# A change to a kernel

A Trainium2 kernel in raw Bass. Each change is traced through the code before it is run; then its result is given, and at the end why.

## The inputs

From the reference program:

~~~python
kernel_name = 'mk_vit_tower_d2_tok_img1024_r4_897436'
~~~

The reference program's inputs, by name, type and shape:

~~~text
x: float32 [32, 3, 96, 96]
L0_tok_W_lin: float32 [256, 768]
L0_tok_b_lin: float32 [256]
L0_tok_class_token: float32 [1, 1, 256]
L0_tok_position_embeddings: float32 [1, 37, 256]
L0_attn_cond_in_W: float32 [256, 128]
L0_attn_rot_theta: float32 [64]
L0_attn_cond_norm_w: float32 [128]
L0_attn_delta_W: float32 [128, 784]
L0_attn_qkv_ramp_logit: float32 [3, 256]
L0_attn_beta_ramp_logit: float32 [16]
L0_attn_ctrl_W: float32 [256, 1056]
L0_attn_ctrl_b: float32 [1056]
L0_attn_q_conv_w: float32 [256, 4]
L0_attn_k_conv_w: float32 [256, 4]
L0_attn_v_conv_w: float32 [256, 4]
L0_attn_out_norm_w: float32 [16]
L0_attn_out_proj_W: float32 [256, 256]
L0_attn_out_proj_b: float32 [256]
L0_ffn_w1: float32 [1024, 256]
L0_ffn_conv_w: float32 [1024, 1, 3]
L0_ffn_conv_b: float32 [1024]
L0_ffn_w2: float32 [256, 1024]
L1_attn_Wq: float32 [16, 16, 256]
L1_attn_bq: float32 [16, 16]
L1_attn_Wk: float32 [16, 16, 256]
L1_attn_bk: float32 [16, 16]
L1_attn_Wv: float32 [16, 16, 256]
L1_attn_bv: float32 [16, 16]
L1_ffn_gate_w: float32 [32, 256]
L1_ffn_gate_bias: float32 [32]
L1_ffn_w_gate: float32 [32, 128, 256]
L1_ffn_w_up: float32 [32, 128, 256]
L1_ffn_w_down: float32 [32, 256, 128]
L1_ffn_sh_gate: float32 [256, 256]
L1_ffn_sh_up: float32 [256, 256]
L1_ffn_sh_down: float32 [256, 256]
~~~

## The kernel

This version passes the check below. Parts that the changes do not touch are left out, as marked.

~~~python
from contextlib import ExitStack
import numpy as np
import concourse.bass as bass
from concourse import mybir
F32, F16, BF16 = mybir.dt.float32, mybir.dt.float16, mybir.dt.bfloat16
ALU = mybir.AluOpType
ACT = mybir.ActivationFunctionType
AX = mybir.AxisListType.X
B, S, D, H = 32, 37, 256, 16
DH = D // H
T = B * S
NP = S - 1
FK = 3 * 16 * 16 // 128
NCH = 4
BC = B // NCH
CH = BC * S
HG, HJ = 4, 4
BW = 128
HID = 1024
FC = HID // 128
NE, NX = 32, 34
NT = (T + 127) // 128
TP = NT * 128
LAST = T - (NT - 1) * 128
BP = B // 2
HALF = T // 2
HT = (HALF + 127) // 128
LEAD = 6
MAGIC = 12582912.0
NEG = -1.0e30
WS = 256.0
AS = 16.0
TWO_PI_HI, TWO_PI_LO = 6.28125, 0.0019353071795864769
SMALL = {}
# ... lines 35 to 39 left out
NSMALL = _at
EVENTS = (
# ... lines 42 to 45 left out
    + ["wlinh", "wlinl", "xth", "xtl", "condh", "condl", "ctrlh", "ctrll", "dwh", "dwl", "wouth", "woutl", "wqkh",
       "wqkl", "gwh", "gwl"]
    + [f"ln{i}_{k}" for i in range(1, 5) for k in ("sq", "rec", "xh", "xl")]
    + ["states", "csq", "crec", "chh", "chl", "dbh", "dbl"]
    + ["conv", "post", "qksq", "qkrec", "kqh", "kql", "vh", "vl"]
    + ["decay", "km", "rload", "u", "bcopy", "ucopy", "later", "added", "prodq", "o", "qcol", "qadded", "ocopy", "oread",
       "osq", "oms", "ors", "on", "ogh", "ogl"]
    + ["wsum", "wq", "xabs", "am1", "mx1_tok", "xq", "fy", "fconv", "sil", "fabs", "am2", "mx2_tok", "scaled", "hq", "taps"]
    + ["pad1", "qk1h", "v1h", "v_one"]
    + [f"qk_out{n}" for n in range(4)] + ["qs0", "qs1", "v3"]
    + ["att_s", "att_max", "att_e", "att_p", "att_hi", "att_lo", "att_t", "att_pa", "att_pb", "att_o", "att_n"]
    + ["combine", "whi", "wsc", "wlo", "gu", "silu", "t1", "a", "ah", "al", "dn", "res"]
)
def plan_tiles():
    place, count = {}, {"act": 0, "dve": 0, "oq": 0}
    def add(key, who):
        count[who] += 1
        place[key] = (len(place), who, count[who])
    def norm(name):
        for q in range(NCH):
            add((name, "m", q), "dve")
        add((name, "v"), "act")
        for q in range(NCH):
            add((name, "r", q), "dve")
# ... lines 70 to 111 left out
    def token_max(name):
        for n in range(3):
            add((name, "t", n), "dve")
        for n in range(3):
            add((name, "r", n), "act")
        for n in range(3):
            add((name, "m", n), "act")
# ... lines 119 to 144 left out
GROUPS = [(t, min(t + 8, S)) for t in range(0, S, 8)]
QGROUPS = [3, 4]
QROWS = GROUPS[QGROUPS[0]][0]
OPARTS = [0, QROWS, S]
QWIDE = 64 * (S - QROWS)
RING, QRING = 3, 3
def q_until(s_):
    if s_ >= 24:
        return min(s_ + 1, 18 + ((s_ - 23) * 19 + 12) // 13)
    return max(0, 9 * (s_ - 3) // 10)
def later_ops(s_):
    g = s_ // 8 + 1
    n = len(GROUPS)
    if g == n:
        return []
    return [(g, g + 1), (g + 1, n)] if s_ + 1 == GROUPS[g][0] and g + 1 < n else [(g, n)]
def finals(s_):
    return s_ - s_ // 8
FORDER = [("f1", 0)] + [x for f in range(1, FC, 2) for x in
                        [("f1", f)] + ([("f1", f + 1)] if f + 1 < FC else []) + [("fc", f)]]
SCALED = (2, 4, 6)
LOW_AT = [3, 5, 7, 9, 11, 13]
VT = (B + 2) // 3
def v_rows(n):
    return min(3 * S, T - 6 * S * n), min(2, VT - 2 * n)
UNITS = [(c, n) for c in range(2) for n in range(BP // 2)]
KK = 3 * DH
PROBE = {"s1": ("op", 1, NCH - 1), "s2": ("f2", 1, NCH - 1), "s3": ("OT", 7)}
ASPLIT = [6, 6, 5, 5, 5, 5]
ASTART = [sum(ASPLIT[:i]) for i in range(len(ASPLIT))]
def tower(nc, a, out, probe=None):
    place = plan_tiles()
    order = list(place)
    with ExitStack() as ctx:
        def sb(name, shape, dt=F32):
            return ctx.enter_context(nc.sbuf_tensor(name, shape, dt))
        def sem(name):
            return ctx.enter_context(nc.semaphore(name))
        ev = {name: sem(name) for name in EVENTS}
# ... lines 184 to 186 left out
        psum = ctx.enter_context(nc.psum_tensor("psum", [128, 8, 512], F32))
        banks = [psum[:, i] for i in range(8)]
        router_bank = {("lg",): 7, **{("hR", n): n % 3 for n in range(5)}, **{("cT", n): 7 for n in range(3)}}
        def bank(key):
            return banks[router_bank[key] if key in router_bank else place[key][0] % 8]
        def who(key):
            return place[key][1]
        def nth(key):
            return place[key][2]
        def full(eng, key):
            eng.wait_ge(filled[who(key)], nth(key))
        hT = sb("hT", [128, 2, T])
        xh = sb("xh", [128, 2, TP], F16)
        xl = sb("xl", [128, 2, TP], F16)
        ident = sb("ident", [128, 128])
        identh = sb("identh", [128, 128], F16)
# ... lines 203 to 210 left out
        ARENA = 44800
        arena = sb("arena", [128, ARENA])
        def carve(at, *shape, dt=F32, parts=128):
            n = int(np.prod(shape))
            words = n if dt == F32 else (n + 1) // 2
            assert at + words <= ARENA, (at, words)
            v = arena[0:parts, at:at + words]
            if dt != F32:
                v = v.bitcast(dt)
            names = "abcde"[:len(shape)]
            return v.rearrange(f"p ({' '.join(names)}) -> p {' '.join(names)}",
                               **{k: s for k, s in zip(names[1:], shape[1:])}) if len(shape) > 1 else v
        def sm(name, i=0, rows=slice(0, 128)):
            return small[rows, SMALL[name][0] + i:SMALL[name][0] + i + 1]
        def after(eng, key):
            eng.wait_ge(emptied[who(key)], nth(key))
        def cols(q, n=CH):
            return slice(q * n, (q + 1) * n)
        def seq(v):
            return v.rearrange("p (b s) -> p b s", s=S)
# ... lines 231 to 236 left out
        LN_AT = 34100
# ... lines 238 to 279 left out
        AB = carve(19100, HJ, 2, S, S)
        bvt = carve(12032, S, HJ, DH)
        ASB = carve(0, 2, S, 128, parts=74)
        KM = carve(30052, 2, B, 2, S, dt=F16)
        KML = carve(9472, 2, B, 2, S, dt=F16)
# ... lines 285 to 313 left out
        ft = carve(33964, T)
        fab = carve(33964, 2, T)
        wqk_raw = carve(0, 3, 2, D)
        wqkh = carve(1536, 3, 2, D, dt=F16)
        wqkl = carve(2304, 3, 2, D, dt=F16)
        q1h = carve(4608, 2, T, dt=F16)
        q1l = carve(5792, 2, T, dt=F16)
        k1h = carve(6976, 2, T, dt=F16)
        k1l = carve(8160, 2, T, dt=F16)
        qs = carve(12064, 8, T, dt=F16, parts=2 * KK)
        ks = carve(16800, 8, 2, T, dt=F16, parts=2 * KK)
        v3 = carve(26272, B, H, DH + 1, dt=F16, parts=3 * S)
        o1 = carve(30624, BP, H, DH)
        vt = carve(30624, 2, VT, H, DH + 1, dt=F16, parts=3 * S)
        e_ = carve(34720, 3, 2 * 8, S)
        p3 = carve(36496, 3, 2 * 8, 3, S, dt=F16)
        pt = carve(40736, 2, 2 * 8, 101, dt=F16)
        pmax = carve(42352, 2, 2 * 8)
        orec = carve(42384, 2, 2 * 8)
        identb = carve(44428, 128, dt=BF16)
        causalb = carve(44492, S + 1, dt=BF16)[:, 0:S]
        qk_dram = nc.dram_tensor("qk", [2, 2, D, T], F16).ap()
        W = carve(0, NX // 2, 2, 2, 3 * D, dt=F16)
        wraw = carve(39200, 2, 3 * D)
        cb_ = carve(27648, 2, HALF)
        sg = carve(29424, HALF)
        t1 = carve(30016, HALF)
        ah = carve(30608, 2, HALF, dt=F16)
        al = carve(31200, 2, HALF, dt=F16)
        htok = carve(31792, NT, D)
        LG = 34352
# ... lines 345 to 355 left out
        wtot = carve(LG + 3600, 2, NT)
        res = carve(LG, HT, D)
        cT = carve(38016, T, parts=32)
        gwr = carve(44060, 2, NE)
        gwh = carve(44124, 2, NE, dt=F16)
        gwl = carve(44156, 2, NE, dt=F16)
        gbias = carve(44188, NE)
        lower = carve(44220, 8, 8)
        PT_BANK, O_BANK = 4, 6
        def s_banks(k):
            return psum[:, 2 * (k % 2):2 * (k % 2) + 2, 0:8 * S]
        def pt_bank(x):
            return banks[PT_BANK + x][0:3 * S].bitcast(F16)[:, 0:8 * 102].rearrange("p (h t) -> p h t", t=102)[:, :, 0:101]
        def o_bank(k):
            return banks[O_BANK + k % 2][:, 0:16 * (DH + 1)].rearrange("p (x v) -> p x v", v=DH + 1)
        comb_dram = nc.dram_tensor("comb", [NE // 2, 2, 2, HALF], F32).ap()
        def added_by(s_, g):
            return sum(len(GROUPS) - 1 - x // 8 for x in range(s_)) + g - s_ // 8
        def row(s_, n=1):
            g = s_ // 8
            return bank(("R", g))[:, 64 * (s_ - 8 * g):64 * (s_ - 8 * g + n)]
        def column(eng, dst, kind, s_, t0, t1, u):
            w = t1 - t0
            a_ = AB[:, :, kind, t0:t1, s_].rearrange("p j t -> p t j").unsqueeze(3).to_broadcast([128, w, HJ, DH])
            u = u.unsqueeze(1).to_broadcast([128, w, HJ, DH])
            return eng.tensor_tensor(dst[:, 0:w * HJ * DH].rearrange("p (t j v) -> p t j v", j=HJ, v=DH), a_, u,
                                     ALU.mult)
        block = ctx.enter_context(nc.Block())
        GATE_UP, ACC = 3, 0
        out_rows = out.rearrange("b s d -> (b s) d")
        def half_tiles(hf):
            return [(i, hf * HALF + 128 * i, min(128, HALF - 128 * i)) for i in range(HT)]
        def moe_sp(sp):
            def weights(i, s_):
                sp.dma_start(wraw[:, s_], a["wmoe"][i, s_]).then_inc(ev[f"wraw{s_}"], 16)
            def combine(hf, i, s_):
                sp.dma_start(cb_[:, s_], comb_dram[i - 1, s_, hf:hf + 1].partition_broadcast(128)).then_inc(
                    ev[f"comb{s_}"], 16)
            for e in range(2, LEAD + 2):
                sp.wait_ge(ev["wlo"], e - 1)
                weights(e // 2, e % 2)
            after(sp, ("cT", 2))
            sp.dma_start(comb_dram.rearrange("i s h t -> (i s) (h t)"), cT).then_inc(ev["comb_out"], 16)
            sp.wait_ge(ev["comb_out"], 16)
            for s_ in range(2):
                combine(0, 1, s_)
            for s_ in range(2):
                sp.wait_ge(ev["wlo"], s_ + LEAD + 1)
                weights((LEAD + 2) // 2, s_)
            for hf in range(2):
                base = NX * hf
                if hf == 0:
                    with sp.Fori(1, (NX - LEAD - 2) // 2) as i:
                        for s_ in range(2):
                            sp.wait_ge(ev["t1"], i * 2 + (s_ + 1))
                            combine(hf, i + 1, s_)
                            sp.wait_ge(ev["wlo"], i * 2 + (s_ + LEAD + 1))
                            weights(i + (LEAD + 2) // 2, s_)
                    first = (NX - LEAD - 2) // 2
                else:
                    first = 1
                with sp.Fori(first, NX // 2 - 1) as i:
                    for s_ in range(2):
                        sp.wait_ge(ev["t1"], i * 2 + (base + s_ + 1))
                        combine(hf, i + 1, s_)
                if hf == 0:
                    for s_ in range(2):
                        sp.wait_ge(ev["t1"], NX - 1 + s_)
                        combine(1, 1, s_)
                sp.wait_ge(ev["res"], hf + 1)
                sp.dma_start(out_rows[hf * HALF:hf * HALF + 512].rearrange("(i p) d -> p i d", p=128),
                             res[:, 0:4]).then_inc(ev["stored"], 16)
                sp.dma_start(out_rows[hf * HALF + 512:(hf + 1) * HALF], res[0:HALF - 512, 4]).then_inc(
                    ev["stored"], 16)
            sp.wait_ge(ev["stored"], 64)
        def moe_pool(pool):
            def low(i, s_):
                return pool.tensor_tensor(W[:, i, s_, 1], wraw[:, s_], W[:, i, s_, 0], ALU.subtract)
            with pool.Fori(LEAD // 2, NX // 2) as i:
                for s_ in range(2):
                    pool.wait_ge(ev["wsc"], i * 2 + (s_ + 1))
                    low(i, s_).then_inc(ev["wlo"], 1)
        def weight_high(act, i, s_, count):
            act.wait_ge(ev[f"wraw{s_}"], count)
            act.activation(W[:, i, s_, 0], wraw[:, s_], ACT.Copy, scale=WS).then_inc(ev["whi"], 1)
            act.activation(wraw[:, s_], wraw[:, s_], ACT.Copy, scale=WS).then_inc(ev["wsc"], 1)
# ... lines 442 to 455 left out
            def turn(e2, s_, first, loop):
                act.wait_ge(ev["gu"], e2 + (s_ + 1))
                if not first or s_:
                    act.wait_ge(ev["a"], e2 + s_)
                act.activation(sg.rearrange("p (c t) -> p c t", c=2), psum[:, GATE_UP:GATE_UP + 2, 0:CH], ACT.Silu,
                               scale=1.0 / WS).then_inc(ev["silu"], 1)
                if not first:
                    act.wait_ge(ev["dn"], e2 + (s_ - 1))
                act.wait_ge(ev["a"], e2 + (s_ + 1))
                act.activation(ah[:, s_], t1, ACT.Copy).then_inc(ev["ah"], 1)
            def combine_rows():
                for n in range(3):
                    w = min(512, T - 512 * n)
                    full(act, ("cT", n))
                    act.activation(cT[:, 512 * n:512 * n + w], bank(("cT", n))[0:32, 0:w], ACT.Copy).then_inc(emptied["act"], 1)
                    after(act, ("cT", n))
# ... lines 472 to 492 left out
            def gated(e2, s_):
                dve.wait_ge(ev["silu"], e2 + (s_ + 1))
                dve.wait_ge(ev["t1"], e2 + (s_ + 1))
                dve.tensor_tensor(t1, t1, sg, ALU.mult).then_inc(ev["a"], 1)
            def rest(e2, s_, first=False):
                if not first:
                    dve.wait_ge(ev["dn"], e2 + (s_ - 1))
                dve.wait_ge(ev["ah"], e2 + (s_ + 1))
                dve.tensor_tensor(al[:, s_], t1, ah[:, s_], ALU.subtract).then_inc(ev["al"], 1)
            def shared(hf, s_):
                e2 = NX * hf
                dve.wait_ge(ev["gu"], e2 + (s_ + 1))
                if hf or s_:
                    dve.wait_ge(ev["al"], e2 + s_)
                dve.tensor_scalar(t1v, up, AS / WS, None, ALU.mult).then_inc(ev["t1"], 1)
                gated(e2, s_)
# ... lines 509 to 543 left out
            def turn(e2, s_, count):
                dve.wait_ge(ev["gu"], e2 + (s_ + 1))
                dve.wait_ge(ev[f"comb{s_}"], count)
                dve.wait_ge(ev["al"], e2 + s_)
                dve.tensor_tensor(t1v, up, cb_[:, s_].rearrange("p (c t) -> p c t", c=2), ALU.mult).then_inc(
                    ev["t1"], 1)
                gated(e2, s_)
                rest(e2, s_)
# ... lines 552 to 591 left out
            def combine_rows():
                pe.wait_ge(ev["combine"], 1)
                for n in range(3):
                    after(pe, ("cT", n - 1) if n else ("lg",))
                    bk = bank(("cT", n))
                    for i in range(4 * n, min(4 * n + 4, NT)):
                        w = min(128, T - 128 * i)
                        ins = pe.transpose(bk[0:32, 128 * (i % 4):128 * (i % 4) + w], wsel[0:w, i], ident[0:w, 0:w])
                    ins.then_inc(filled[who(("cT", n))], 1)
# ... lines 601 to 613 left out
            def down(hf, i, s_, e2, start=False, stop=False):
                pe.wait_ge(ev["al"], e2 + (s_ + 1))
                for t, _, m in half_tiles(0):
                    dst = psum[0:m, ACC + t // 2, (t % 2) * D:(t % 2) * D + D]
                    lo, hi = al[:, s_, 128 * t:128 * t + m], ah[:, s_, 128 * t:128 * t + m]
                    pe.matmul(dst, hi, W[:, i, s_, 0, 2 * D:3 * D], start=start and t % 2 == 0, stop=False, skip_group_check=True)
                    pe.matmul(dst, hi, W[:, i, s_, 1, 2 * D:3 * D], start=False, stop=False, skip_group_check=True)
                    ins = pe.matmul(dst, lo, W[:, i, s_, 0, 2 * D:3 * D], start=False, stop=stop, skip_group_check=True)
                ins.then_inc(ev["dn"], 1)
# ... lines 623 to 640 left out
        def _(sp):
            def load(dst, src, name):
                sp.dma_start(dst, src).then_inc(ev[name], 16)
            load(small[:], a["small"], "l_small")
            load(wlin, a["wlin"], "l_wlin")
# ... lines 646 to 656 left out
            after(sp, ("A", HJ - 1, 1, len(ASPLIT) - 1))
            load(w1raw, a["w1"], "l_w1")
            load(w2raw, a["w2"], "l_w1")
            after(sp, ("f2", 1, NCH - 1))
            load(wqk_raw, a["wqkv"], "l_wqkv")
            load(gwr, a["gate_w"], "l_gw")
            load(gbias, a["gate_bias"].partition_broadcast(128), "l_gw")
            for e in range(2):
                load(wraw[:, e], a["wmoe"][0, e], f"wraw{e}")
            for c in range(2):
                for i, hi, lo in ((1, k1h, k1l), (0, q1h, q1l)):
                    after(sp, ("qk1", i, c, NCH - 1))
                    for kind, x in enumerate((hi, lo)):
                        load(qk_dram[i, kind, 128 * c:128 * c + 128], x[:, c], f"qk_out{2 * c + i}")
                if c == 0:
                    sp.wait_ge(ev["pad1"], 1)
                for i in (1, 0):
                    sp.wait_ge(ev[f"qk_out{2 * c + i}"], 32)
                    for x in range(2):
                        for n, kind in enumerate((0, 1, 0) if i else (0, 0, 1)):
                            rows = qk_dram[i, kind].rearrange("(c p x d) t -> c x d p t", c=2, p=4, x=2)[c, x]
                            at = slice(KK * x + DH * n, KK * x + DH * n + DH)
                            load(ks[at, 4 * c:4 * c + 4, x] if i else qs[at, 4 * c:4 * c + 4], rows, f"qs{c}")
                if c == 0:
                    after(sp, ("v1", (VT + 1) // 2 - 1))
                    for n, kind in enumerate((0, 1, 0)):
                        for b in range(3):
                            m = (B - b + 2) // 3
                            for r, w in ((0, 32), (32, S - 32)):
                                load(v3[S * n + r:S * n + r + w, b:B:3].rearrange("p b h v -> p b (h v)"),
                                     vt[S * b + r:S * b + r + w, kind, 0:m].rearrange("p n h v -> p n (h v)"), "v3")
            if not probe:
                moe_sp(sp)
            if probe:
                after(sp, PROBE[probe])
                sp.dma_start(out, hT[:]).then_inc(ev["stored"], 16)
                sp.wait_ge(ev["stored"], 16)
        @block.gpsimd
        def _(pool):
            chain = [0]
            def link(ins, hold=True):
                chain[0] += 1
                ins.then_inc(own["pool"], 1)
                if hold:
                    pool.wait_ge(own["pool"], chain[0])
# ... lines 702 to 773 left out
                    else:
                        link(ins, hold=False)
            for i, f in enumerate(SCALED):
                if i == 0:
                    after(pool, ("mx2", "r", 2))
                pool.tensor_tensor(sil[:, f], sil[:, f], rcb, ALU.mult).then_inc(ev["scaled"], 1)
            after(pool, ("f2", 1, NCH - 1))
            link(pool.memset(vt[:, 0], 1.0))
            pool.memset(vt[:, 1], 0.0).then_inc(ev["v_one"], 1)
            pool.memset(ks, 0.0).then_inc(ev["pad1"], 1)
            for k in range(len(UNITS)):
                pool.wait_ge(ev["att_hi"], k + 1)
                pool.tensor_tensor(p3[0:101, k % 3, :, 2], e_[0:101, k % 3], p3[0:101, k % 3, :, 0],
                                   ALU.subtract).then_inc(ev["att_lo"], 1)
                if k in LOW_AT:
                    e = LOW_AT.index(k)
                    pool.wait_ge(ev["wsc"], e + 1)
                    pool.tensor_tensor(W[:, e // 2, e % 2, 1], wraw[:, e % 2], W[:, e // 2, e % 2, 0],
                                       ALU.subtract).then_inc(ev["wlo"], 1)
            moe_pool(pool)
        @block.scalar
        def _(act):
            chain = [0]
            def link(ins, hold=True):
                chain[0] += 1
                ins.then_inc(own["act"], 1)
                if hold:
                    act.wait_ge(own["act"], chain[0])
            def norm(name, split=True):
                for q in range(NCH):
                    after(act, (name, "m", q))
                    act.activation(sq[:, :, cols(q)], xc[:, :, cols(q)], ACT.Square).then_inc(ev[name + "_sq"], 1)
                full(act, (name, "v"))
                act.activation(sd, bank((name, "v"))[:, 0:CH], ACT.Sqrt, bias=eps[:, 0:1]).then_inc(emptied["act"], 1)
                for q in range(NCH):
                    after(act, (name, "r", q))
                    if split:
                        act.activation(xh[:, :, cols(q)], xc[:, :, cols(q)], ACT.Copy).then_inc(ev[name + "_xh"], 1)
            act.wait_ge(ev["l_wlin"], 16)
            act.activation(wlinh, wlin, ACT.Copy).then_inc(ev["wlinh"], 1)
            for q in range(NCH):
                act.wait_ge(ev[f"l_x{q}"], 16)
                n = BC * NP
                act.activation(xth[:, :, cols(q, n)], xraw[:, :, cols(q, n)], ACT.Copy).then_inc(ev["xth"], 1)
            act.wait_ge(ev["ang"], 1)
            act.activation(trig, angk, ACT.Sin).then_inc(ev["trig"], 1)
# ... lines 820 to 822 left out
            act.wait_ge(ev["l_cond"], 16)
            act.activation(condh, cond_raw, ACT.Copy).then_inc(ev["condh"], 1)
            act.wait_ge(ev["l_ctrl"], 16)
            act.activation(ctrlh, ctrl_raw, ACT.Copy).then_inc(ev["ctrlh"], 1)
            act.wait_ge(ev["dw"], 1)
            act.activation(dwh, delta_raw, ACT.Copy).then_inc(ev["dwh"], 1)
            act.wait_ge(ev["l_wout"], 16)
            act.activation(wouth, wout_raw, ACT.Copy).then_inc(ev["wouth"], 1)
            norm("ln1")
            for i, dst in ((0, rp), (1, rs_)):
                for q in range(NCH):
                    full(act, ("p", i, q))
                    act.activation(dst[:, cols(q)], bank(("p", i, q))[:, 0:CH], ACT.Copy).then_inc(emptied["act"], 1)
            for c in range(2):
                for q in range(NCH):
# ... lines 838 to 852 left out
            def through_silu(m):
                act.wait_ge(ev["conv"], m + 1)
                act.activation(post[:, m], acc[:, m % 2], ACT.Silu).then_inc(ev["post"], 1)
                act.wait_ge(ev["post"], m + 1)
                if m < 4:
                    act.activation(squares[:, m], post[:, m], ACT.Square).then_inc(ev["qksq"], 1)
                else:
                    act.activation(vh[:, m - 4], post[:, m], ACT.Copy).then_inc(ev["vh"], 1)
# ... lines 861 to 895 left out
            def weight_sums():
                for i, w in ((0, w1raw), (1, w2raw)):
                    act.wait_ge(ev["l_w1"], 32)
                    act.activation(wabs, w.rearrange("p a b -> p (a b)"), ACT.Abs,
                                   accum_out=wsum[:, i:i + 1]).then_inc(ev["wsum"], 1)
                    act.wait_ge(ev["wsum"], i + 1)
# ... lines 902 to 920 left out
            for q in range(NCH):
                act.activation(ogh[:, :, cols(q)], og[:, :, cols(q)], ACT.Copy).then_inc(ev["ogh"], 1)
            def token_max(name):
                for kind, dst in (("r", rcb), ("m", mxb)):
                    for n in range(3):
                        w = min(512, T - 512 * n)
                        full(act, (name, kind, n))
                        act.activation(dst[:, 512 * n:512 * n + w], bank((name, kind, n))[:, 0:w], ACT.Copy).then_inc(emptied["act"], 1)
            norm("ln2", split=False)
            act.activation(sq, xc, ACT.Abs).then_inc(ev["xabs"], 1)
# ... lines 931 to 952 left out
            act.wait_ge(ev["l_wqkv"], 16)
            act.activation(wqkh, wqk_raw, ACT.Copy).then_inc(ev["wqkh"], 1)
            act.wait_ge(ev["l_gw"], 32)
            act.activation(gwh, gwr, ACT.Copy).then_inc(ev["gwh"], 1)
            for c in range(2):
                for i, name, hi in ((1, "bk", k1h), (0, "bq", q1h)):
# ... lines 959 to 961 left out
                                       bias=sm(name, c)).then_inc(ev["qk1h"], 1)
                if c == 0:
                    act.wait_ge(ev["v_one"], 1)
                    for n in range((VT + 1) // 2):
                        full(act, ("v1", n))
                        m, w = v_rows(n)
                        act.activation(vt[0:m, 0, 2 * n:2 * n + w, :, 0:DH],
                                       bank(("v1", n))[0:m, 0:D * w].rearrange("p (i h v) -> p i h v", i=w, h=H),
                                       ACT.Copy).then_inc(ev["v1h"], 1)
            for k in range(len(UNITS) + 2):
                if k < len(UNITS):
                    act.wait_ge(ev["att_e"], k + 1)
                    act.activation(e_[0:101, k % 3], e_[0:101, k % 3], ACT.Exp, scale=DH ** -0.5).then_inc(ev["att_p"], 1)
                    act.wait_ge(ev["att_p"], k + 1)
                    if k >= 3:
                        act.wait_ge(ev["att_t"], 2 * (k - 2))
                    act.activation(p3[0:101, k % 3, :, 0:2], e_[0:101, k % 3].unsqueeze(2).to_broadcast([101, 16, 2, S]),
                                   ACT.Copy).then_inc(ev["att_hi"], 1)
                    if k in LOW_AT:
                        e = LOW_AT.index(k)
                        weight_high(act, e // 2, e % 2, 16 * (e // 2 + 1))
                x = k - 2
                if x >= 0:
                    act.wait_ge(ev["att_t"], 2 * x + 1)
                    if x >= 2:
                        act.wait_ge(ev["att_o"], x - 1)
                    act.activation(pt[0:3 * S, x % 2, 0:8], pt_bank(0), ACT.Copy).then_inc(ev["att_pa"], 1)
            norm("ln4")
            moe_act(act, link)
        @block.vector
        def _(dve):
            chain = [0]
            def link(ins, hold=True):
                chain[0] += 1
                ins.then_inc(own["dve"], 1)
                if hold:
                    dve.wait_ge(own["dve"], chain[0])
            def norm(name, split=True):
# ... lines 1000 to 1006 left out
                for q in range(NCH):
                    full(dve, (name, "r", q))
                    dve.tensor_tensor(xc[:, :, cols(q)], xc[:, :, cols(q)], bank((name, "r", q))[
                        :, 0:CH].unsqueeze(1).to_broadcast([128, 2, CH]), ALU.mult).then_inc(emptied["dve"], 1)
                    if q == NCH - 1:
                        after(dve, (name, "r", q))
# ... lines 1013 to 1020 left out
            def low_images(q):
                dve.wait_ge(ev["xth"], q + 1)
                dve.tensor_tensor(xtl[:, :, cols(q, n)], xraw[:, :, cols(q, n)], xth[:, :, cols(q, n)],
                                           ALU.subtract).then_inc(ev["xtl"], 1)
                dve.wait_ge(ev["xtl"], q + 1)
# ... lines 1026 to 1042 left out
            def tok_evac(q):
                for c in range(2):
                    full(dve, ("tok", c, q))
                    pc = small[:, pos0 + c * S + 1:pos0 + (c + 1) * S]
                    dve.tensor_tensor(seq(hT[:, c])[:, q * BC:(q + 1) * BC, 1:S],
                                              bank(("tok", c, q))[:, 0:n].rearrange("p (b s) -> p b s", s=NP),
                                              pc.unsqueeze(1).to_broadcast([128, BC, NP]), ALU.add).then_inc(emptied["dve"], 1)
                    after(dve, ("tok", c, q))
# ... lines 1051 to 1072 left out
            def by_pos(x):
                return x.unsqueeze(1).to_broadcast([128, B, S])
# ... lines 1075 to 1119 left out
            def low_qk(m):
                dve.wait_ge(ev["kqh"], m + 1)
                kq = 1 - m // 2
                dve.tensor_tensor(kql[:, m % 2, :, kq, :], seq(post[:, m]), kqh[:, m % 2, :, kq, :],
                                           ALU.subtract).then_inc(ev["kql"], 1)
# ... lines 1125 to 1169 left out
            def reduce_o(t):
                dve.wait_ge(ev["prodq"], t + 1)
                w = t + 1
                dve.tensor_reduce(o[:, t], prodq[:, t % 2, 0:HJ * DH * w].rearrange("p (j v s) -> p j v s", j=HJ, v=DH),
                                  AX, ALU.add).then_inc(ev["o"], 1)
# ... lines 1175 to 1203 left out
            def quantise():
                full(dve, ("ws",))
                dve.tensor_scalar(wsum[:, 2:4], bank(("ws",))[:, 0:2], 1.0 / HID, 1e-5, ALU.mult, ALU.max).then_inc(emptied["dve"], 1)
                after(dve, ("ws",))
                link(dve.reciprocal(wsum[:, 0:2], wsum[:, 2:4]))
                for i, (w, wq) in enumerate(((w1raw, w1q), (w2raw, w2q))):
                    flat = w.rearrange("p a b -> p (a b)")
                    link(dve.tensor_scalar(flat, flat, wsum[:, i:i + 1], MAGIC, ALU.mult, ALU.add))
                    link(dve.tensor_scalar(flat, flat, -MAGIC, 1.0, ALU.add, ALU.min))
                    dve.tensor_scalar(wq.rearrange("p a b -> p (a b)"), flat, -1.0, None, ALU.max).then_inc(ev["wq"], 1)
                    dve.wait_ge(ev["wq"], i + 1)
# ... lines 1215 to 1283 left out
            def largest(f):
                dve.wait_ge(ev["fabs"], f + 1)
                dve.tensor_tensor(am, fab[:, 0] if f == 0 else am, fab[:, f % 2], ALU.max).then_inc(ev["am2"], 1)
                dve.wait_ge(ev["am2"], f + 1)
# ... lines 1288 to 1335 left out
            for c in range(2):
                for i, name, hi, lo in ((1, "bk", k1h, k1l), (0, "bq", q1h, q1l)):
                    for q in range(NCH):
                        done += 1
                        dve.wait_ge(ev["qk1h"], done)
                        dve.scalar_tensor_tensor(lo[:, c, cols(q)], bank(("qk1", i, c, q))[:, 0:CH], sm(name, c),
                                                 hi[:, c, cols(q)], ALU.add, ALU.subtract).then_inc(emptied["dve"], 1)
                if c == 0:
                    for n in range((VT + 1) // 2):
                        m, w = v_rows(n)
                        dve.wait_ge(ev["v1h"], n + 1)
                        dve.tensor_tensor(vt[0:m, 1, 2 * n:2 * n + w, :, 0:DH],
                                          bank(("v1", n))[0:m, 0:D * w].rearrange("p (i h v) -> p i h v", i=w, h=H),
                                          vt[0:m, 0, 2 * n:2 * n + w, :, 0:DH], ALU.subtract).then_inc(emptied["dve"], 1)
            for k in range(len(UNITS) + 3):
                if k < len(UNITS):
                    dve.wait_ge(ev["att_s"], k + 1)
                    sc1 = s_banks(k)[0:101].rearrange("p i (h s) -> p i h s", s=S)
                    dve.tensor_reduce(pmax[0:101, k % 2].rearrange("p (i h) -> p i h", i=2), sc1, AX, ALU.max).then_inc(ev["att_max"], 1)
                    dve.wait_ge(ev["att_max"], k + 1)
                    if k >= 3:
                        dve.wait_ge(ev["att_lo"], k - 2)
                    dve.tensor_tensor(e_[0:101, k % 3].rearrange("p (i h) s -> p i h s", i=2), sc1,
                                      pmax[0:101, k % 2].rearrange("p (i h) -> p i h", i=2).unsqueeze(3).to_broadcast([101, 2, 8, S]),
                                      ALU.subtract).then_inc(ev["att_e"], 1)
                x = k - 2
                if 0 <= x < len(UNITS):
                    dve.wait_ge(ev["att_t"], 2 * x + 2)
                    if x >= 2:
                        dve.wait_ge(ev["att_o"], x - 1)
                    dve.tensor_copy(pt[0:3 * S, x % 2, 8:16], pt_bank(1)).then_inc(ev["att_pb"], 1)
                x = k - 3
                if x >= 0:
# ... lines 1369 to 1390 left out
        def _(pe):
            def fill(key):
                n = place[key][0]
                if n >= 8:
                    after(pe, order[n - 8])
                return banks[n % 8]
            def product(dst, wh, wl, mh, ml, start, stop):
                pe.matmul(dst, wh, mh, start=start, stop=False)
                pe.matmul(dst, wh, ml, start=False, stop=False)
                return pe.matmul(dst, wl, mh, start=False, stop=stop)
# ... lines 1401 to 1460 left out
            def control(ps, w, wd, q):
                for k in range(2):
                    product(ps, ctrlh[:, k, w], ctrll[:, k, w], xh[:, k, cols(q)], xl[:, k, cols(q)], k == 0, False)
                return product(ps, dwh[:, wd], dwl[:, wd], chh[:, cols(q)], chl[:, cols(q)], False, True)
# ... lines 1465 to 1623 left out
            for c in range(2):
                for i in (1, 0):
                    for q in range(NCH):
# ... lines 1627 to 1630 left out
                        for k in range(2):
                            ins = product(ps, wqkh[:, i, k, w], wqkl[:, i, k, w], xh[:, k, cols(q)], xl[:, k, cols(q)],
                                          k == 0, k == 1)
                        ins.then_inc(filled[who(("qk1", i, c, q))], 1)
                if c == 0:
                    for n in range((VT + 1) // 2):
                        bk = fill(("v1", n))
                        m = v_rows(n)[0]
                        for x in range(v_rows(n)[1]):
                            w = slice(3 * S * (2 * n + x), 3 * S * (2 * n + x) + m)
                            for k in range(2):
                                ins = product(bk[0:m, D * x:D * x + D], xh[:, k, w], xl[:, k, w], wqkh[:, 2, k],
                                              wqkl[:, 2, k], k == 0, k == 1)
                        ins.then_inc(filled[who(("v1", n))], 1)
            after(pe, ("qk1", 0, 1, NCH - 1))
            def scores(k):
                c, n = UNITS[k]
                if n == 0:
                    pe.wait_ge(ev[f"qs{c}"], 16 * 12)
                if k >= 2:
                    pe.wait_ge(ev["att_e"], k - 1)
                for i in range(2):
                    ps = s_banks(k)[:, i]
                    pe.matmul(ps[0:101], identb[0:101, 0:101], causalb[0:101].unsqueeze(1).to_broadcast([101, 8, S]),
                              start=True, stop=False, skip_group_check=True)
                    for par in range(2):
                        t0, m = (4 * n + 2 * i + par) * S, (64, S)[par]
                        for p in range(4):
                            ins = pe.matmul(ps[64 * par:64 * par + m, 2 * S * p:2 * S * p + 2 * S],
                                            qs[:, 4 * c + p, t0:t0 + m], ks[:, 4 * c + p, :, t0:t0 + S], start=False,
                                            stop=True, skip_group_check=True)
                ins.then_inc(ev["att_s"], 1)
            def turn_probs(k):
                pe.wait_ge(ev["att_lo"], k + 1)
                if k:
                    pe.wait_ge(ev["att_pa"], k)
                    pe.wait_ge(ev["att_pb"], k)
                for i in range(2):
                    for h in range(8):
                        ins = pe.transpose(pt_bank(i)[:, h], p3[0:101, k % 3, 8 * i + h].rearrange("p i s -> p (i s)"),
                                           identh[0:101, 0:101])
                    ins.then_inc(ev["att_t"], 1)
            def mix(k):
                c, n = UNITS[k]
                if k == 0:
                    pe.wait_ge(ev["v3"], 16 * 18)
                pe.wait_ge(ev["att_pa"], k + 1)
                pe.wait_ge(ev["att_pb"], k + 1)
                if k >= 2:
                    pe.wait_ge(ev["att_n"], k - 1)
                for i in range(2):
                    for bi in range(2):
                        m = (64, S)[bi]
                        for h in range(8):
                            ins = pe.matmul(o_bank(k)[64 * bi:64 * bi + m, 8 * i + h],
                                            pt[0:3 * S, k % 2, 8 * i + h, 64 * bi:64 * bi + m],
                                            v3[:, 4 * n + 2 * i + bi, 8 * c + h], start=True, stop=True)
                ins.then_inc(ev["att_o"], 1)
            for k in range(len(UNITS) + 3):
                if k < len(UNITS):
                    scores(k)
                if 0 <= k - 2 < len(UNITS):
                    turn_probs(k - 2)
                if k >= 3:
                    mix(k - 3)
            pe.wait_ge(ev["att_n"], len(UNITS))
            for n in range(8):
                bk = fill(("OT", n))
# ... lines 1699 to 1706 left out
def lay_out(i):
# ... lines 1708 to 1715 left out
    par = np.concatenate([np.arange(0, BW, 2), np.arange(1, BW, 2)])
# ... lines 1717 to 1723 left out
    halves = lambda w: np.stack([w[:128], w[128:]])
# ... lines 1725 to 1731 left out
    def put(name, v):
        s[:v.shape[0], SMALL[name][0]:SMALL[name][1]] = v
# ... lines 1734 to 1751 left out
    put("onw", np.tile(f["L0_attn_out_norm_w"], 128 // DH).reshape(128, 1))
    a["small"] = s
    return a
def kernel(**inputs):
    import concourse.bacc as _bacc
    from concourse.bass_utils import run_bass_kernel_spmd as _run
    nc = _bacc.Bacc("TRN2", target_bir_lowering=False, num_devices=1)
    arrays = {"in_" + n: v for n, v in lay_out(inputs).items()}
    a = {n[3:]: nc.dram_tensor(n, v.shape, mybir.dt.from_np(v.dtype), kind="ExternalInput").ap()
         for n, v in arrays.items()}
    out = nc.dram_tensor("out", (B, S, D), F32, kind="ExternalOutput").ap()
    tower(nc, a, out)
    r = _run(nc, [arrays], core_ids=[0])
    return r.results[0]["out"]
~~~

## The check

Each version is built for the chip and then run in the instruction-level simulator with its race detector on. The run must end, and the outputs must be finite and agree with the reference within bounds. A version can fail by a data race, a semaphore race, a deadlock, NaN or inf, wrong values, a read of memory that it has not written, or a refusal by the build. The simulator fills memory that was never written with NaN and refuses most reads of bytes that still belong to an earlier tile.

## Change 1, to the kernel above

~~~diff
--- before.py
+++ after.py
@@ -52,7 +52,7 @@
        "osq", "oms", "ors", "on", "ogh", "ogl"]
     + ["wsum", "wq", "xabs", "am1", "mx1_tok", "xq", "fy", "fconv", "sil", "fabs", "am2", "mx2_tok", "scaled", "hq", "taps"]
     + ["pad1", "qk1h", "v1h", "v_one"]
-    + [f"qk_out{n}" for n in range(4)] + ["qs0", "qs1", "v3"]
+    + ["v3", "turned", "turned_act", "turned_dve"]
     + ["att_s", "att_max", "att_e", "att_p", "att_hi", "att_lo", "att_t", "att_pa", "att_pb", "att_o", "att_n"]
     + ["combine", "whi", "wsc", "wlo", "gu", "silu", "t1", "a", "ah", "al", "dn", "res"]
 )
@@ -167,6 +167,12 @@
 VT = (B + 2) // 3
 def v_rows(n):
     return min(3 * S, T - 6 * S * n), min(2, VT - 2 * n)
+PICK = ((0, 0, 1), (0, 1, 0))
+TURNED = [(c, p, h, i) for c in range(2) for p in range(4) for h in range(2) for i in (1, 0)]
+def turner(t):
+    return ("dve", "act")[(t // 2 + t) % 2]
+def turned_by(who, t):
+    return sum(turner(x) == who for x in range(t + 1))
 UNITS = [(c, n) for c in range(2) for n in range(BP // 2)]
 KK = 3 * DH
 PROBE = {"s1": ("op", 1, NCH - 1), "s2": ("f2", 1, NCH - 1), "s3": ("OT", 7)}
@@ -320,8 +326,9 @@
         q1l = carve(5792, 2, T, dt=F16)
         k1h = carve(6976, 2, T, dt=F16)
         k1l = carve(8160, 2, T, dt=F16)
-        qs = carve(12064, 8, T, dt=F16, parts=2 * KK)
-        ks = carve(16800, 8, 2, T, dt=F16, parts=2 * KK)
+        qs = carve(12064, 8, T, dt=F16, parts=64 + KK)
+        ks = carve(16800, 8, T, dt=F16, parts=64 + KK)
+        picks = carve(9344, 2, 2, 4, 64 + KK, dt=F16)
         v3 = carve(26272, B, H, DH + 1, dt=F16, parts=3 * S)
         o1 = carve(30624, BP, H, DH)
         vt = carve(30624, 2, VT, H, DH + 1, dt=F16, parts=3 * S)
@@ -332,7 +339,6 @@
         orec = carve(42384, 2, 2 * 8)
         identb = carve(44428, 128, dt=BF16)
         causalb = carve(44492, S + 1, dt=BF16)[:, 0:S]
-        qk_dram = nc.dram_tensor("qk", [2, 2, D, T], F16).ap()
         W = carve(0, NX // 2, 2, 2, 3 * D, dt=F16)
         wraw = carve(39200, 2, 3 * D)
         cb_ = carve(27648, 2, HALF)
@@ -362,6 +368,19 @@
         gbias = carve(44188, NE)
         lower = carve(44220, 8, 8)
         PT_BANK, O_BANK = 4, 6
+        def stack(eng, name):
+            for t, (c, p, h, i) in enumerate(TURNED):
+                if turner(t) == name:
+                    eng.wait_ge(ev["turned"], t + 1)
+                    dst = (ks if i else qs)[:, 4 * c + p, 2 * CH * h:2 * CH * h + 2 * CH].rearrange("p (i t) -> p i t", i=2)
+                    src = psum[0:64 + KK, 2 * (t % 4):2 * (t % 4) + 2, 0:CH]
+                    if name == "act":
+                        eng.activation(dst, src, ACT.Copy).then_inc(ev["turned_act"], 1)
+                    else:
+                        eng.tensor_copy(dst, src).then_inc(ev["turned_dve"], 1)
+        def stacked(eng, t):
+            for name in ("act", "dve"):
+                eng.wait_ge(ev["turned_" + name], turned_by(name, t))
         def s_banks(k):
             return psum[:, 2 * (k % 2):2 * (k % 2) + 2, 0:8 * S]
         def pt_bank(x):
@@ -663,28 +682,13 @@
             load(gbias, a["gate_bias"].partition_broadcast(128), "l_gw")
             for e in range(2):
                 load(wraw[:, e], a["wmoe"][0, e], f"wraw{e}")
-            for c in range(2):
-                for i, hi, lo in ((1, k1h, k1l), (0, q1h, q1l)):
-                    after(sp, ("qk1", i, c, NCH - 1))
-                    for kind, x in enumerate((hi, lo)):
-                        load(qk_dram[i, kind, 128 * c:128 * c + 128], x[:, c], f"qk_out{2 * c + i}")
-                if c == 0:
-                    sp.wait_ge(ev["pad1"], 1)
-                for i in (1, 0):
-                    sp.wait_ge(ev[f"qk_out{2 * c + i}"], 32)
-                    for x in range(2):
-                        for n, kind in enumerate((0, 1, 0) if i else (0, 0, 1)):
-                            rows = qk_dram[i, kind].rearrange("(c p x d) t -> c x d p t", c=2, p=4, x=2)[c, x]
-                            at = slice(KK * x + DH * n, KK * x + DH * n + DH)
-                            load(ks[at, 4 * c:4 * c + 4, x] if i else qs[at, 4 * c:4 * c + 4], rows, f"qs{c}")
-                if c == 0:
-                    after(sp, ("v1", (VT + 1) // 2 - 1))
-                    for n, kind in enumerate((0, 1, 0)):
-                        for b in range(3):
-                            m = (B - b + 2) // 3
-                            for r, w in ((0, 32), (32, S - 32)):
-                                load(v3[S * n + r:S * n + r + w, b:B:3].rearrange("p b h v -> p b (h v)"),
-                                     vt[S * b + r:S * b + r + w, kind, 0:m].rearrange("p n h v -> p n (h v)"), "v3")
+            after(sp, ("v1", (VT + 1) // 2 - 1))
+            for n, kind in enumerate((0, 1, 0)):
+                for b in range(3):
+                    m = (B - b + 2) // 3
+                    for r, w in ((0, 32), (32, S - 32)):
+                        load(v3[S * n + r:S * n + r + w, b:B:3].rearrange("p b h v -> p b (h v)"),
+                             vt[S * b + r:S * b + r + w, kind, 0:m].rearrange("p n h v -> p n (h v)"), "v3")
             if not probe:
                 moe_sp(sp)
             if probe:
@@ -780,7 +784,16 @@
             after(pool, ("f2", 1, NCH - 1))
             link(pool.memset(vt[:, 0], 1.0))
             pool.memset(vt[:, 1], 0.0).then_inc(ev["v_one"], 1)
-            pool.memset(ks, 0.0).then_inc(ev["pad1"], 1)
+            link(pool.memset(picks, 0.0))
+            for pattern in range(2):
+                for n, kind in enumerate(PICK[pattern]):
+                    for x in range(2):
+                        ins = pool.tensor_copy(picks[:, pattern, kind, :, 64 * x + DH * n:64 * x + DH * n + DH],
+                                               identh[:].rearrange("p (i x d) -> p i x d", i=4, x=2)[:, :, x])
+                        if (pattern, n, x) == (1, 2, 1):
+                            ins.then_inc(ev["pad1"], 1)
+                        else:
+                            link(ins, hold=False)
             for k in range(len(UNITS)):
                 pool.wait_ge(ev["att_hi"], k + 1)
                 pool.tensor_tensor(p3[0:101, k % 3, :, 2], e_[0:101, k % 3], p3[0:101, k % 3, :, 0],
@@ -968,6 +981,7 @@
                         act.activation(vt[0:m, 0, 2 * n:2 * n + w, :, 0:DH],
                                        bank(("v1", n))[0:m, 0:D * w].rearrange("p (i h v) -> p i h v", i=w, h=H),
                                        ACT.Copy).then_inc(ev["v1h"], 1)
+            stack(act, "act")
             for k in range(len(UNITS) + 2):
                 if k < len(UNITS):
                     act.wait_ge(ev["att_e"], k + 1)
@@ -1347,6 +1361,7 @@
                         dve.tensor_tensor(vt[0:m, 1, 2 * n:2 * n + w, :, 0:DH],
                                           bank(("v1", n))[0:m, 0:D * w].rearrange("p (i h v) -> p i h v", i=w, h=H),
                                           vt[0:m, 0, 2 * n:2 * n + w, :, 0:DH], ALU.subtract).then_inc(emptied["dve"], 1)
+            stack(dve, "dve")
             for k in range(len(UNITS) + 3):
                 if k < len(UNITS):
                     dve.wait_ge(ev["att_s"], k + 1)
@@ -1642,26 +1657,44 @@
                                 ins = product(bk[0:m, D * x:D * x + D], xh[:, k, w], xl[:, k, w], wqkh[:, 2, k],
                                               wqkl[:, 2, k], k == 0, k == 1)
                         ins.then_inc(filled[who(("v1", n))], 1)
-            after(pe, ("qk1", 0, 1, NCH - 1))
+            halves = ((q1h, q1l), (k1h, k1l))
+            for t, (c, p, h, i) in enumerate(TURNED):
+                if t == 0:
+                    pe.wait_ge(ev["pad1"], 1)
+                    after(pe, ("qk1", 0, 1, NCH - 1))
+                if t >= 4:
+                    pe.wait_ge(ev["turned_" + turner(t - 4)], turned_by(turner(t - 4), t - 4))
+                for x in range(2):
+                    for kind in range(2):
+                        ins = pe.matmul(psum[0:64 + KK, 2 * (t % 4) + x, 0:CH], picks[:, i, kind, p],
+                                        halves[i][kind][:, c, cols(2 * h + x)], start=kind == 0, stop=kind == 1)
+                ins.then_inc(ev["turned"], 1)
             def scores(k):
                 c, n = UNITS[k]
-                if n == 0:
-                    pe.wait_ge(ev[f"qs{c}"], 16 * 12)
+                if k < 2:
+                    stacked(pe, len(TURNED) - 4 + k)
+                elif n == 0:
+                    stacked(pe, len(TURNED) - 1)
                 if k >= 2:
                     pe.wait_ge(ev["att_e"], k - 1)
+                for x in range(2):
+                    pe.matmul(s_banks(k)[0:101, x], identb[0:101, 0:101],
+                              causalb[0:101].unsqueeze(1).to_broadcast([101, 8, S]), start=True, stop=False,
+                              skip_group_check=True)
                 for i in range(2):
-                    ps = s_banks(k)[:, i]
-                    pe.matmul(ps[0:101], identb[0:101, 0:101], causalb[0:101].unsqueeze(1).to_broadcast([101, 8, S]),
-                              start=True, stop=False, skip_group_check=True)
                     for par in range(2):
                         t0, m = (4 * n + 2 * i + par) * S, (64, S)[par]
-                        for p in range(4):
-                            ins = pe.matmul(ps[64 * par:64 * par + m, 2 * S * p:2 * S * p + 2 * S],
-                                            qs[:, 4 * c + p, t0:t0 + m], ks[:, 4 * c + p, :, t0:t0 + S], start=False,
-                                            stop=True, skip_group_check=True)
+                        for h in range(8):
+                            rows = slice(64 * (h % 2), 64 * (h % 2) + KK)
+                            at = S * (4 * i + h // 2)
+                            ins = pe.matmul(s_banks(k)[64 * par:64 * par + m, h % 2, at:at + S],
+                                            qs[rows, 4 * c + h // 2, t0:t0 + m], ks[rows, 4 * c + h // 2, t0:t0 + S],
+                                            start=False, stop=True, skip_group_check=True)
                 ins.then_inc(ev["att_s"], 1)
             def turn_probs(k):
                 pe.wait_ge(ev["att_lo"], k + 1)
+                if k == 0:
+                    stacked(pe, len(TURNED) - 1)
                 if k:
                     pe.wait_ge(ev["att_pa"], k)
                     pe.wait_ge(ev["att_pb"], k)
@@ -1683,7 +1716,7 @@
                         m = (64, S)[bi]
                         for h in range(8):
                             ins = pe.matmul(o_bank(k)[64 * bi:64 * bi + m, 8 * i + h],
-                                            pt[0:3 * S, k % 2, 8 * i + h, 64 * bi:64 * bi + m],
+                                            pt[0:3 * S, k % 2, 8 * (h % 2) + 4 * i + h // 2, 64 * bi:64 * bi + m],
                                             v3[:, 4 * n + 2 * i + bi, 8 * c + h], start=True, stop=True)
                 ins.then_inc(ev["att_o"], 1)
             for k in range(len(UNITS) + 3):
~~~

### Trace

1. Hunks in order.
 - EVENTS: drops `qk_out0..3`, `qs0`, `qs1`; adds `turned`, `turned_act`, `turned_dve`.
 - Helpers: `PICK`, `TURNED` (2·4·2·2 = 32 entries), `turner`, `turned_by`.
 - Carves: `qs` and `ks` get 112 partitions, `ks` loses its pair dimension, `picks` appears at 9344; `qk_dram` goes.
 - `stack` and `stacked`: copies from PSUM bank pairs into `qs`/`ks`, and PE waits.
 - SP: the DRAM round trip goes; the `v3` loads stay.
 - Pool: `picks` is built in place of the `ks` memset, with `pad1` on the last copy.
 - ACT and DVE each call `stack`.
 - PE: selection matmuls, new `scores` layout, an extra wait in `turn_probs`, permuted `pt` index in `mix`.

2. Carves. T = 1184. `k1l` ends at 8160 + 1184 = 9344. `picks` holds 2·2·4·112 = 1792 fp16, 896 words: 9344 to 10240, below `qs` at 12064. `qs` takes 4736 words and ends at 16800, where `ks` starts; `ks` ends at 21536, below `v3` at 26272. `W` covers 0 to 24576 at 768 words per expert. Experts 0 to 5, written in attention, end at 4608, exactly where `q1h` starts. `picks` lies under experts 12 and 13; Pool's printed `moe_pool` comes after attention, and the ACT writes of those experts sit in `moe_act`, partly left out. No printed overlap of live data. What the FFN stage kept at 9344 to 10240 is left out; Pool writes there only after `after(pool, ("f2", 1, NCH - 1))`.

3. Pool. `link(pool.memset(picks, 0.0))` holds, so the zeros have landed before any copy. Each copy takes `identh` viewed as (i x d) = 4·2·16 at fixed x, shape [128,4,16], into columns `64x+16n` to `+16` of four pairs, also [128,4,16]. Both are SBUF fp16, legal for GpSimd. The whole-tile memset is contiguous. Only the twelfth copy, (1,2,1), increments `pad1`. Does `pad1 >= 1` cover the other eleven? The Trainium skill's GPSIMD page has each core start instruction N+1 only when its share of N is done, with completion needing all eight cores; the copies keep each partition on its own core. The twelfth completion therefore follows the others. The writer of `identh` is left out.

4. Selection values. Column 64x+16n+d of pair p has a one at channel 32p+16x+d, which is head 8c+2p+x. Queries use pattern 0, kinds (0,0,1); keys use pattern 1, kinds (0,1,0). The removed loads used `(0, 1, 0) if i else (0, 0, 1)`, the same. `picks[:, i, kind, p]` pairs with `halves[i][kind]`, with q first. Each output row receives one fp16 value times one plus zeros, so the copy back to fp16 is exact. Columns 48 to 63 are zero, so rows 48 to 63 are written zeros and nothing in the copied 112 rows is unwritten.

5. Selection matmul shapes and ordering. Output is `psum[0:112, 2*(t%4)+x, 0:296]`, inside one bank; weights [128,112], moving [128,296]. At t = 0, PE waits `pad1` and `after(pe, ("qk1", 0, 1, NCH - 1))`. DVE empties the qk1 tiles, then v1, then the c = 1 tiles, in queue order, and each DVE read of a qk1 or v1 tile waits `qk1h` or `v1h` from ACT. The last emptied count covers the low halves, the high halves and all bank readers. No earlier reader of the banks remains.

6. Ring of four slots. `turner` gives dve, act, act, dve for t = 0 to 3, then t = 4: (2+4)%2 = 0, dve; t = 5 act; t = 6: 9%2, act; t = 7 dve. Each slot keeps one copier. At t = 4, PE waits `turned_dve >= 1` (t = 0). At t = 17 it waits for t = 13, act: the act members up to 13 are 1,2,5,6,9,10,13, so 7. At t = 31 it waits for t = 27, dve: 14. Every counter has one incrementing engine, each strictly FIFO, so no wait can be met by the wrong increment. The last matmul of four carries `turned`; the TensorE page has matmuls complete in program order.

7. `stack` shapes. dst `[112, 592]` split as [112,2,296]; src `psum[0:112, pair, 0:296]` is [112,2,296]. Column base 592h matches `cols(2*h + x)`, 296(2h+x). ACT and DVE may read PSUM and write fp16 SBUF. They sit in different slots, so no bank is shared between the two copiers or with the PE write in progress.

8. Could attention start on a slot still being copied? `scores(0)` waits `stacked` through t = 28, which clears banks 0 and 1; `scores(1)` through t = 29 for banks 2 and 3. Both cover t ≤ 15, all of c = 0. k = 8 is c = 1, n = 0 and waits for t = 31. `turn_probs(0)` waits for t = 31 before touching banks 4 and 5; `mix(0)` is later on the same queue, so banks 6 and 7 are free too.

9. Deadlock? PE produces all 32 `turned` before `scores(0)`. ACT and DVE reach `stack` after their c loops, which depend on earlier PE fills, ACT's `qk1h` and `v1h`, and `v_one`; `v_one` and `pad1` depend only on the FFN end. No cycle.

10. `scores` operands. Rows 0:48 or 64:112 for both `qs` and `ks`, base 0 or 64; output base 0 with 64 rows, or 64 with 37. The largest t0 with 64 rows is 30·37 = 1110, ending at 1174 of 1184. `at` = 37(4i + h//2) reaches 259 + 37 = 296. Two row tiles now run side by side: do they share a bank? The PSUM page makes different row tiles in one bank a software hazard. Here h%2 picks both the row tile and the bank, so row tile 0 writes only the even bank and row tile 64 only the odd one. The 101-row mask matmuls use rows of both tiles, and both precede the products, opening each bank once with `start=True`. Column tiles in one bank use disjoint partitions, which that page allows. The mask sets the bits over 296 columns, so all later products add.

11. Layout downstream. The flat softmax index becomes 8(h%2) + 4i + h//2. The max, exp, `p3` and transposes act per flat index. `mix` reads `pt[..., 8 * (h % 2) + 4 * i + h // 2, ...]` and writes `o_bank` at `8 * i + h`, so later readers keep their order. Check i = 1, h = 3: bank 1, block 5, flat 13; `mix` reads 8+4+1 = 13. Matches.

12. SP removal. The `v3` loads still follow `after(sp, ("v1", ...))`, whose DVE increments follow ACT's `v1h` and so `v_one`. The count is 3·3·2 = 18 loads, matching `16 * 18`. The old PE waits on `qs0`/`qs1` are replaced by `stacked`. Visible uses of the removed events are all gone.

13. Weighing. No fault is found. The riskiest new accesses are PE's read of `picks` behind one `pad1`, closed by step 3 (with the memset held by `link`), and the reuse of banks 0 to 3 by `scores`, closed by `stacked(pe, len(TURNED) - 4 + k)`. The remaining risk is the unseen earlier tenants of 9344 to 10240 and the writer of `identh`. The forecast is a pass.

Verdict before the run: it passes the check (chance of passing: 86 in 100).

### Result

The version passed the check.

## Why change 1 passed

A near version failed with a data race:

~~~text
PsumBankConflict: PSUM bank conflict (core 0): PE WRITE(psum) and the earlier PE WRITE(psum) both use PSUM bank 0, partitions 0-31, and nothing orders them: the earlier instruction is PE instruction #2868 and engine PE is only synchronized with PE instructions through #2854. PSUM collision: two Tensor Engine matmuls from different row tiles (stationary operands at SBUF partitions 0 and 64, tiling mode 64x64) write the same PSUM bank quadrant (partitions 0-63 and 0-63) without ordering. The PE array runs different row tiles of one tiling mode concurrently; on trn2 this is NRT error 1004 (PSUM_COLLISION) at 4 or more fp32 columns per matmul and silently wrong sums at 1-2 columns.
[cut]
~~~

From that version to this one:

~~~diff
--- before.py
+++ after.py
@@ -1678,15 +1678,17 @@
                 if k >= 2:
                     pe.wait_ge(ev["att_e"], k - 1)
+                for x in range(2):
+                    pe.matmul(s_banks(k)[0:101, x], identb[0:101, 0:101],
+                              causalb[0:101].unsqueeze(1).to_broadcast([101, 8, S]), start=True, stop=False,
+                              skip_group_check=True)
                 for i in range(2):
-                    ps = s_banks(k)[:, i]
-                    pe.matmul(ps[0:101], identb[0:101, 0:101], causalb[0:101].unsqueeze(1).to_broadcast([101, 8, S]),
-                              start=True, stop=False, skip_group_check=True)
                     for par in range(2):
                         t0, m = (4 * n + 2 * i + par) * S, (64, S)[par]
                         for h in range(8):
                             rows = slice(64 * (h % 2), 64 * (h % 2) + KK)
-                            ins = pe.matmul(ps[64 * par:64 * par + m, S * h:S * h + S], qs[rows, 4 * c + h // 2, t0:t0 + m],
-                                            ks[rows, 4 * c + h // 2, t0:t0 + S], start=False, stop=True,
-                                            skip_group_check=True)
+                            at = S * (4 * i + h // 2)
+                            ins = pe.matmul(s_banks(k)[64 * par:64 * par + m, h % 2, at:at + S],
+                                            qs[rows, 4 * c + h // 2, t0:t0 + m], ks[rows, 4 * c + h // 2, t0:t0 + S],
+                                            start=False, stop=True, skip_group_check=True)
                 ins.then_inc(ev["att_s"], 1)
             def turn_probs(k):
@@ -1715,5 +1717,5 @@
                         for h in range(8):
                             ins = pe.matmul(o_bank(k)[64 * bi:64 * bi + m, 8 * i + h],
-                                            pt[0:3 * S, k % 2, 8 * i + h, 64 * bi:64 * bi + m],
+                                            pt[0:3 * S, k % 2, 8 * (h % 2) + 4 * i + h // 2, 64 * bi:64 * bi + m],
                                             v3[:, 4 * n + 2 * i + bi, 8 * c + h], start=True, stop=True)
                 ins.then_inc(ev["att_o"], 1)
~~~

The change puts even heads of `qs`/`ks` at partitions 0 to 47 and odd heads at 64 to 111. The score matmuls therefore alternate between two row tiles, with nothing on PE ordering one against the next. The place most likely to break is the bank each writes.

The line that holds it is `s_banks(k)[64 * par:64 * par + m, h % 2, at:at + S]`: `h % 2` chooses both the rows and the bank, so each bank gets products from one row tile only. Both mask matmuls run first. `at = S * (4 * i + h // 2)` gives eight blocks of 37 columns per bank, and `mix` undoes the order with `8 * (h % 2) + 4 * i + h // 2`.

The near version wrote `ps[64 * par:64 * par + m, S * h:S * h + S]` with `ps = s_banks(k)[:, i]`, so heads of both parities went to one bank. Its message names stationary operands at partitions 0 and 64, 64x64 tiling, bank 0, partitions 0-63 twice: likely two neighbouring heads with `par` 0. The rule is in the message and in the Trainium skill's PSUM page: different row tiles of one tiling mode may not write one bank quadrant at once, and software must order them. Disjoint columns do not help.

On a chip. No chip run of this version is shown, and a pass in the simulator leaves that open.

The trace in hindsight. The forecast was right, and step 10 decided it: it asked whether two row tiles share a bank and closed it with `h % 2`. The near version's message confirms that rule.

Recounted: `picks` 9344 to 10240, the PE wait at t = 17 of 7 and at t = 31 of 14, flat index 13, and 18 `v3` loads all hold.

One number is false: step 2 has `W` cover 0 to 24576, which counts 32 experts, but `W = carve(0, NX // 2, 2, 2, 3 * D, dt=F16)` with `NX` = 34 covers 0 to 26112. That is still below `v3` at 26272, so the forecast does not change.

Steps 2, 3 and 13 left open the earlier users of 9344 to 10240 and the writer of `identh`; the pass settles both for the simulator. Step 2 also rested on the partly omitted `moe_act`.

To carry over. When operands move to start partitions 0 and 64 so that small-K matmuls run as separate row tiles, check that each PSUM bank quadrant receives unordered matmuls of one tiling mode from one row tile only, and that later readers follow the new column order.
